# Adjacency staging moved into the unused part of the output accumulator, with double-buffered turned blocks during most of the first head

A Trainium2 kernel in raw Bass, reviewed for correctness before it was run.

## The reference

~~~python
import numpy as np
import jax
import jax.numpy as jnp
def _softmax(x, axis=-1):
    return jax.nn.softmax(x, axis=axis)
def _gelu(x):
    return jax.nn.gelu(x, approximate=True)
def _silu(x):
    return jax.nn.silu(x)
def _sigmoid(x):
    return jax.nn.sigmoid(x)
def _layernorm(x, axis=-1, eps=1e-05):
    m = jnp.mean(x, axis=axis, keepdims=True)
    v = jnp.var(x, axis=axis, keepdims=True)
    return (x - m) / jnp.sqrt(v + eps)
def _scatter_add(tgt, idx, src, axis=0):
    return tgt.at[idx].add(src)
def _segment_sum(src, seg, n):
    return jax.ops.segment_sum(src, seg, n)
kernel_name = 'mk_adj_resnorm_d1_adj_r2_cd0312'
def setup_inputs(seed: int=0):
    np.random.seed(seed)
    _w = jnp.asarray
    def _rec_inputs():
        import jax
        import jax.numpy as jnp
        _gk = jax.random.key(seed)
        x = -0.000929 + 1 * jax.random.normal(jax.random.fold_in(_gk, 1), (2048, 256), jnp.float32)
        _a = jax.random.bernoulli(jax.random.fold_in(_gk, 2), 0.00390625, (2048, 2048))
        _af = _a.astype(jnp.float32)
        _af = _af * jax.random.uniform(jax.random.fold_in(_gk, 3), (2048, 2048), jnp.float32, 0.05, 5.22011)
        adj = _af
        return (x, adj)
    x, adj = _rec_inputs()
    def _L0_gnn_setup():
        import jax, jax.numpy as jnp
        import numpy as np
        N = 1024
        HID = 256
        H = 8
        key = jax.random.key(seed)
        ks = jax.random.split(key, 8)
        x = jax.random.normal(ks[0], (N, HID), dtype=jnp.float32)
        sp = jax.random.normal(ks[1], (N, N), dtype=jnp.float32)
        zero_mask = jax.random.uniform(ks[2], (N, N)) < 0.2
        spatial_encoding = jnp.where(zero_mask, 0.0, sp)
        edge_encoding = jax.random.normal(ks[3], (N, N), dtype=jnp.float32)
        s = 1.0 / np.sqrt(HID)
        Wq = jax.random.normal(ks[4], (HID, HID * H), dtype=jnp.float32) * s
        Wk = jax.random.normal(ks[5], (HID, HID * H), dtype=jnp.float32) * s
        Wv = jax.random.normal(ks[6], (HID, HID * H), dtype=jnp.float32) * s
        Wout = jax.random.normal(ks[7], (HID * H, HID), dtype=jnp.float32) * (1.0 / np.sqrt(HID * H))
        return {'x': x, 'spatial_encoding': spatial_encoding, 'edge_encoding': edge_encoding, 'Wq': Wq, 'Wk': Wk, 'Wv': Wv, 'Wout': Wout}
    _L0_gnn_all = _L0_gnn_setup()
    _L0_gnn_in = {k: v for k, v in _L0_gnn_all.items() if k in ('Wq', 'Wk', 'Wv', 'Wout')}
    del _L0_gnn_all
    return {'x': x, 'adj': adj, 'L0_gnn_Wq': _L0_gnn_in['Wq'], 'L0_gnn_Wk': _L0_gnn_in['Wk'], 'L0_gnn_Wv': _L0_gnn_in['Wv'], 'L0_gnn_Wout': _L0_gnn_in['Wout']}
def reference(x, adj, L0_gnn_Wq, L0_gnn_Wk, L0_gnn_Wv, L0_gnn_Wout):
    import jax
    import jax.numpy as jnp
    def _L0_gnn_ref(x, spatial_encoding, edge_encoding, Wq, Wk, Wv, Wout):
        import jax, jax.numpy as jnp
        import numpy as np
        N = 1024
        HID = 256
        H = 8
        n, d = x.shape
        h = Wq.shape[1] // d
        scale = d ** (-0.5)
        q = (x @ Wq).reshape(h, n, d)
        k = (x @ Wk).reshape(h, n, d)
        v = (x @ Wv).reshape(h, n, d)
        a = jnp.einsum('hnd,hmd->hnm', q, k) * scale
        a = a + spatial_encoding + edge_encoding
        mask = spatial_encoding == 0.0
        a = jnp.where(mask, -1000000.0, a)
        a = jax.nn.softmax(a, axis=-1)
        a = jnp.where(mask, 0.0, a)
        out = jnp.einsum('hnm,hmd->hnd', a, v)
        out = out.transpose(1, 0, 2).reshape(n, h * d)
        return out @ Wout
    x = _layernorm(x + _L0_gnn_ref(x, adj, adj, L0_gnn_Wq, L0_gnn_Wk, L0_gnn_Wv, L0_gnn_Wout), axis=-1)
    return x
_drawn_inputs = setup_inputs
def setup_inputs(seed=0):
    import zlib
    import numpy as np
    out = dict(_drawn_inputs(seed))
    spreads = {}
    factors = {}
    for name, (base, spread) in spreads.items():
        noise = np.random.default_rng([zlib.crc32(name.encode()), seed]).standard_normal(out[name].shape)
        drawn = base * np.exp(spread * noise) if base else spread * noise
        out[name] = jnp.asarray(drawn.astype(out[name].dtype))
    for name, factor in factors.items():
        out[name] = (out[name] * factor).astype(out[name].dtype)
    return out
~~~

## The kernel before

This version passed the check below.

~~~python
from contextlib import ExitStack
import concourse.bass as bass
from concourse import mybir
F32 = mybir.dt.float32
F32R = mybir.dt.float32r
U8 = mybir.dt.uint8
ALU = mybir.AluOpType
ACT = mybir.ActivationFunctionType
AX_X = mybir.AxisListType.X
P = 128
BANK = 512
HI, LO = 0, 1
BIG = 2.0 ** 100
FLOOR = -1.0e6
NO_FLOOR = -(2.0 ** 120)
LOWEST = -3.0e38
EPS = 1e-5
QUAD, QUADS = 32, 4
LAG = 3
RING = 6
SLOTS = 5
def graph_attention_layernorm(nc, x, adj, wq, wk, wv, wout, out):
    N, D = x.shape
    H = wq.shape[1] // D
    C = N // (N // H)
    R = N // H
    KC = D // P
    HALVES = R // P
    TILES = C * HALVES
    BANKS = N // BANK
    TPB = BANK // P
    CHUNKS = N // P
    ALL = H * TILES
    SCALE = float(D) ** -0.5
    assert C == H and KC == 2 and HALVES == 2 and BANKS == 4 and BANK == KC * R and TILES == 16
    with ExitStack() as ctx:
        def sem(name):
            return ctx.enter_context(nc.semaphore(name))
        def sbuf(name, shape, dt=F32, where=ctx):
            return where.enter_context(nc.sbuf_tensor(name, shape, dt))
        m_dram = nc.dram_tensor("m_dram", [TILES, P, N], F32, kind="Internal").ap()
        y_acc = sbuf("y_acc", [P, TILES, D])
        ident = sbuf("ident", [P, P])
        k_split = sbuf("k_split", [P, 2, KC, N], F32R)
        v_split = sbuf("v_split", [P, CHUNKS, 2, D], F32R)
        q_split = [sbuf(f"q_split{i}", [P, 2, KC, R], F32R) for i in range(2)]
        vt_split = [sbuf(f"vt_split{i}", [P, 2, KC, R], F32R) for i in range(2)]
        before = ExitStack()
        raw_places = []
        for i in range(SLOTS + 1):
            sbuf(f"high_place{i}", [P, KC, D], where=before)
            raw_places.append(sbuf(f"raw_w{i}", [P, KC, D], where=before))
        sbuf("high_place_x", [P, HALVES, D], where=before)
        raw_x = sbuf("raw_x", [P, HALVES, D], where=before)
        raw_slot, raw_wout = raw_places[:SLOTS], raw_places[SLOTS]
        before.close()
        w_slot = [sbuf(f"w_slot{i}", [P, 2, KC, D], F32R) for i in range(SLOTS)]
        w_out = sbuf("w_out", [P, 2, KC, D], F32R)
        x_t = sbuf("x_t", [P, 2, KC, R], F32R)
        m_sb = [sbuf(f"m_sb{i}", [P, N]) for i in range(2)]
        t_p = sbuf("t_p", [P, N])
        blocks = [sbuf(f"blocks{i}", [P, N]) for i in range(2)]
        p_turned = sbuf("p_turned", [P, N])
        p_split = [sbuf(f"p_split{i}", [P, 2, N], F32R) for i in range(2)]
        ONE_PLACE = TILES - 2
        adj_place = [blocks[1][:, i * BANK:(i + 1) * BANK] for i in range(BANKS)]
        def turned_place(tau):
            return blocks[(tau - ONE_PLACE + 1) % 2 if tau >= ONE_PLACE else 0]
        def turned_before(tau):
            return tau - 1 if tau < ONE_PLACE else tau - 2 if tau > ONE_PLACE else None
        by_pool, by_dve = {}, {}
        for a in range(TILES * BANKS):
            t, q = divmod(a, BANKS)
            kind = by_pool if q in ((2,) if t == 0 else (1, 2, 3)) else by_dve
            kind[a] = len(kind) + 1
        zero_mark = [sbuf(f"zero_mark{i}", [P, BANK], U8) for i in range(3)]
        small = sbuf("small", [P, 180])
        taken = [0]
        def part_of_small(n):
            taken[0] += n
            return small[:, taken[0] - n:taken[0]]
        maxima = part_of_small(TILES * (BANKS + 1)).rearrange("p (t b) -> p t b", t=TILES)
        neg_max, row_sum, floor_exp, rdenom, count, no_mask = (part_of_small(TILES) for _ in range(6))
        chunk_count = part_of_small(BANKS)
        ln = sbuf("ln", [P, 144])
        bn = ln[:, 0:6]
        mean_var = ln[:, 8:8 + 2 * TILES].rearrange("p (t s) -> p t s", s=2)
        var_eps, std, rstd, newton, inv = (ln[:, 64 + i * TILES:64 + (i + 1) * TILES] for i in range(5))
        y_bank = [ctx.enter_context(nc.psum_tensor(f"y_bank{i}", [P, BANK], F32)) for i in range(2)]
        bank = [ctx.enter_context(nc.psum_tensor(f"bank{i}", [P, BANK], F32)) for i in range(RING)]
        ident_filled, ident_ready = sem("ident_filled"), sem("ident_ready")
        x_loaded = sem("x_loaded")
        w_loaded = [sem(f"w_loaded{i}") for i in range(SLOTS)]
        w_hi, w_lo = sem("w_hi"), sem("w_lo")
        wout_loaded, wout_hi, wout_lo = sem("wout_loaded"), sem("wout_hi"), sem("wout_lo")
        y_loaded = [sem(f"y_loaded{i}") for i in range(2)]
        projected, proj_hi = sem("projected"), sem("proj_hi")
        scores_done = sem("scores_done")
        emptied = [sem(f"emptied{i}") for i in range(RING)]
        max_ready, exp_done, floor_done = sem("max_ready"), sem("exp_done"), sem("floor_done")
        turned = sem("turned")
        shuffled = [sem(f"shuffled{i}") for i in range(QUADS)]
        p_hi, p_lo = sem("p_hi"), sem("p_lo")
        denom_ready, rdenom_ready = sem("denom_ready"), sem("rdenom_ready")
        y_done, y_half, y_added = sem("y_done"), sem("y_half"), sem("y_added")
        adj_loaded = [sem(f"adj_loaded{i}") for i in range(4)]
        marked, m_scaled, m_by_pool, m_by_dve = sem("marked"), sem("m_scaled"), sem("m_by_pool"), sem("m_by_dve")
        counted, floor_part, floors = sem("counted"), sem("floor_part"), sem("floors")
        m_stored = [sem(f"m_stored{i}") for i in range(2)]
        m_loaded = [sem(f"m_loaded{i}") for i in range(2)]
        bn_ready, mv_ready, ln_var, ln_std = sem("bn_ready"), sem("mv_ready"), sem("ln_var"), sem("ln_std")
        ln_step, normed, stored = sem("ln_step"), sem("normed"), sem("stored")
        adj_rows = adj.rearrange("(f p c) j -> c f p j", f=HALVES, c=C)
        x_pairs = x.rearrange("(f p c) e -> c p f e", f=HALVES, c=C)
        out_tokens = out.rearrange("(f p c) e -> f p c e", f=HALVES, c=C)
        y_tokens = y_acc[:].rearrange("p (c f) e -> p f c e", f=HALVES)
        TERMS = [(a, b, k) for k in range(KC) for a, b in ((HI, HI), (HI, LO), (LO, HI))]
        home, nth, fills = {}, {}, [0] * RING
        def give_home(key):
            r = len(home) % RING
            fills[r] += 1
            home[key] = (r, fills[r])
            if key[0] != "s":
                nth[key] = len(nth)
        w_order = {}
        def in_order(key):
            give_home(key)
            if key[0] in ("k", "q", "vt"):
                w_order[key] = len(w_order)
        LAST_Q = 2 * (C - 2)
        TURN_X = LAST_Q + 1
        FIRST_V = {(0, 3): (("vt", 0), ("vt", 1)), (1, 0): (("v", 0), ("vt", 2)), (1, 1): (("v", 1), ("vt", 3)),
                   (1, 2): (("v", 2), ("vt", 4)), (1, 3): (("v", 3), ("vt", 5)), (2, 0): (("v", 4), ("vt", 6)),
                   (2, 1): (("v", 5), ("vt", 7)), (2, 2): (("v", 6),), (2, 3): (("v", 7),)}
        LATER_V = {(1, 2): (("vt", 0),), (1, 3): (("vt", 1),), (2, 0): (("v", 0), ("vt", 2), ("v", 1), ("vt", 3)),
                   (2, 1): (("v", 2), ("vt", 4)), (2, 2): (("v", 3), ("vt", 5)), (2, 3): (("v", 4), ("vt", 6)),
                   (3, 0): (("v", 5), ("vt", 7)), (3, 1): (("v", 6), ("v", 7))}
        FIRST_K = {(0, 0): (4, 5), (0, 1): (6, 7)}
        NEXT_K = {(TILES - 1, 0): (0,), (TILES - 1, 1): (1, 2), (TILES - 1, 2): (3, 4), (TILES - 1, 3): (5, 6)}
        def due(tau, b):
            h, t = divmod(tau, TILES)
            if h >= H:
                return
            for c in FIRST_K.get((t, b), ()) if h == 0 else ((C - 1,) if (t, b) == (0, 0) else ()):
                yield "k", h, c
            if t % 2 == 0 and t <= LAST_Q and b == (2 if tau == 0 else 1):
                yield "q", h, t // 2 + 1
            for kind, c in (LATER_V if h else FIRST_V).get((t, b), ()):
                yield kind, h, c
            if h + 1 < H:
                if (t, b) == (TURN_X, 3):
                    yield "x", h + 1
                if (t, b) == (TILES - 2, 2):
                    yield "q", h + 1, 0
                for c in NEXT_K.get((t, b), ()):
                    yield "k", h + 1, c
        START = (("k", 0, 0), ("k", 0, 1), ("q", 0, 0), ("k", 0, 2), ("k", 0, 3))
        in_order(("x", 0))
        for key in START:
            in_order(key)
        for tau in range(ALL):
            for b in range(BANKS):
                in_order(("s", tau, b))
                for key in due(tau, b):
                    in_order(key)
        w_keys = list(w_order)
        W_FROM = {"k": wk, "q": wq, "vt": wv}
        LAST_TILES = ALL - 2
        EARLY_NORM = TILES - 4
        NORM_PARTS = [slice(0, EARLY_NORM), slice(EARLY_NORM, TILES - 2), slice(TILES - 2, TILES)]
        FIRST_NORM = slice(0, 3)
        def q_slot(h, c):
            return q_split[(h * C + c) % 2]
        def halves(bank_ap):
            return bank_ap[:].rearrange("p (o r) -> p o r", o=2)
        def place_of(key, part):
            kind, h = key[0], key[1]
            if kind == "x":
                return x_t[:, part]
            if kind == "k":
                return k_split[:, part, :, key[2] * R:(key[2] + 1) * R]
            if kind == "q":
                return q_slot(h, key[2])[:, part]
            if kind == "vt":
                return vt_split[key[2] % 2][:, part]
            return v_split[:, key[2] * HALVES:(key[2] + 1) * HALVES, part, :]
        def w_of(key):
            return w_slot[w_order[key] % SLOTS]
        def w_columns(n):
            kind, _, c = w_keys[n]
            return W_FROM[kind].rearrange("(k p) n -> p k n", p=P)[:, :, c * D:(c + 1) * D]
        def rows_of(w, h):
            return w[h * R:(h + 1) * R, :].rearrange("(a p) e -> p a e", p=P)
        def quad(i):
            return slice(i * QUAD, (i + 1) * QUAD)
        def m_piece(a):
            t, q = divmod(a, BANKS)
            rows = BANK // C
            return m_sb[t % 2][:].rearrange("p (c r) -> p c r", c=C)[:, :, q * rows:(q + 1) * rows]
        def moved_by_sync(tau):
            return QUADS - 1 if tau < ALL - 1 else QUADS // 2
        def by_chunk(ap):
            return ap.rearrange("p (j i b) -> p j i b", i=QUADS, b=QUAD)
        with nc.Block() as block:
            @block.sync
            def _(sp):
                def load_x(h):
                    if h:
                        sp.wait_ge(projected, nth["q", h - 1, C - 1] + 1)
                    sp.dma_start(raw_x[:], rows_of(x, h)).then_inc(x_loaded, 16)
                def load_w(n):
                    sp.dma_start(raw_slot[n % SLOTS][:], w_columns(n)).then_inc(w_loaded[n % SLOTS], 16)
                def load_wout(h):
                    if h:
                        sp.wait_ge(projected, nth["v", h - 1, C - 1] + 1)
                    sp.dma_start(raw_wout[:], rows_of(wout, h)).then_inc(wout_loaded, 16)
                def m_of(a):
                    if a in by_pool:
                        sp.wait_ge(m_by_pool, by_pool[a])
                    else:
                        sp.wait_ge(m_by_dve, by_dve[a])
                def load_adj(t, q):
                    if t >= TILES:
                        return
                    if t:
                        m_of((t - 1) * BANKS + q)
                    sp.dma_start(adj_place[q], adj_rows[t // 2, t % 2][:, q * BANK:(q + 1) * BANK]
                                 ).then_inc(adj_loaded[q], 16)
                def store_m(t):
                    for a in (t * BANKS, t * BANKS + 2, t * BANKS + 3):
                        m_of(a)
                    if t >= 2:
                        sp.wait_ge(m_stored[t % 2], 16 * (t // 2))
                    sp.dma_start(m_dram[t], m_sb[t % 2][:]).then_inc(m_stored[t % 2], 16)
                def load_y(c):
                    if c >= 2:
                        sp.wait_ge(y_loaded[c % 2], 16 * (c // 2))
                    sp.dma_start(y_acc[:, c * HALVES:(c + 1) * HALVES], x_pairs[c]).then_inc(y_loaded[c % 2], 16)
                def shuffle(tau, i):
                    if i == 0:
                        sp.wait_ge(turned, tau + 1)
                    if tau:
                        sp.wait_ge(p_lo, 4 * (tau - 1) + i + 1)
                    for j in range(moved_by_sync(tau)):
                        sp.dma_start(p_turned[quad(j), i * BANK:(i + 1) * BANK],
                                     turned_place(tau)[quad(i), j * BANK:(j + 1) * BANK]).then_inc(shuffled[i], 16)
                load_x(0)
                load_w(1)
                load_adj(0, 0)
                load_w(2)
                load_w(3)
                load_adj(0, 1)
                load_w(4)
                load_adj(0, 2)
                load_adj(0, 3)
                load_wout(0)
                for q in range(BANKS):
                    load_adj(1, q)
                for tau in range(ALL + 1):
                    h, t = divmod(tau, TILES)
                    if h == 0:
                        store_m(t)
                        load_adj(t + 2, 0)
                        if t % 2:
                            load_y(t // 2)
                    for i in range(QUADS):
                        if tau:
                            shuffle(tau - 1, i)
                        if i == 1 and t == LAST_Q and h + 1 < H:
                            load_x(h + 1)
                    if h == 0:
                        for q in range(1, BANKS):
                            load_adj(t + 2, q)
                    if t == 5 and h + 1 < H:
                        load_wout(h + 1)
                def store_out(first, stop):
                    for f in range(HALVES):
                        sp.dma_start(out_tokens[f][:, first:stop], y_tokens[:, f, first:stop]).then_inc(stored, 16)
                sp.wait_ge(normed, EARLY_NORM)
                store_out(0, EARLY_NORM // HALVES)
                sp.wait_ge(normed, TILES - 2)
                store_out(EARLY_NORM // HALVES, C - 1)
                for t in range(TILES - 2, TILES):
                    sp.wait_ge(normed, t + 1)
                    sp.dma_start(out_tokens[t % 2][:, t // 2], y_tokens[:, t % 2, t // 2]).then_inc(stored, 16)
                sp.wait_ge(stored, 16 * 3 * HALVES)
            @block.tensor
            def _(pe):
                def own(key):
                    r, fill = home[key]
                    if fill > 1:
                        pe.wait_ge(emptied[r], fill - 1)
                    return bank[r]
                def wait_emptied(key):
                    r, fill = home[key]
                    pe.wait_ge(emptied[r], fill)
                def project(key, left, right):
                    dst = own(key)
                    for o in range(2):
                        for i, (a, b, k) in enumerate(TERMS):
                            mm = nc.tensor.matmul(dst[:, o * R:(o + 1) * R], left[:, a, k, o * P:(o + 1) * P],
                                                  right[:, b, k, :], start=(i == 0), stop=(i == len(TERMS) - 1))
                    mm.then_inc(projected, 1)
                def project_x(key):
                    wait_emptied(("x", key[1]))
                    pe.wait_ge(w_lo, w_order[key] + 1)
                    project(key, w_of(key), x_t)
                def project_v(key):
                    kind, h, c = key
                    pe.wait_ge(wout_lo, h + 1)
                    wait_emptied(("vt", h, c))
                    project(key, vt_split[c % 2], w_out)
                def turn_x(h):
                    dst = own(("x", h))
                    pe.wait_ge(x_loaded, 16 * (h + 1))
                    for kc in range(KC):
                        for f in range(HALVES):
                            mm = nc.tensor.transpose(dst[:, kc * R + f * P:kc * R + (f + 1) * P],
                                                     raw_x[:, f, kc * P:(kc + 1) * P], ident[:])
                    mm.then_inc(projected, 1)
                def scores(tau, b):
                    h, t = divmod(tau, TILES)
                    f = t % 2
                    dst = own(("s", tau, b))
                    q = q_slot(h, t // 2)
                    if b == 0 and f == 0:
                        wait_emptied(("q", h, t // 2))
                    if t == 0:
                        wait_emptied(("k", h, 2 * b))
                        wait_emptied(("k", h, 2 * b + 1))
                    for i, (a, kk, k) in enumerate(TERMS):
                        mm = nc.tensor.matmul(dst[:], q[:, a, k, f * P:(f + 1) * P],
                                              k_split[:, kk, k, b * BANK:(b + 1) * BANK],
                                              start=(i == 0), stop=(i == len(TERMS) - 1))
                    mm.then_inc(scores_done, 1)
                def values(tau, g):
                    h, t = divmod(tau, TILES)
                    y = y_bank[tau % 2]
                    if g == 0:
                        pe.wait_ge(p_lo, 4 * (tau + 1))
                        if tau >= 2:
                            pe.wait_ge(y_added, tau - 1)
                    if t == 0:
                        wait_emptied(("v", h, 2 * g))
                        wait_emptied(("v", h, 2 * g + 1))
                    chunks = range(TPB * g, TPB * (g + 1))
                    for j in chunks:
                        nc.tensor.matmul(y[:], p_split[tau % 2][:, HI, j * P:(j + 1) * P],
                                         v_split[:, j].rearrange("p s d -> p (s d)"), start=(j == 0), stop=False)
                    for j in chunks:
                        mm = nc.tensor.matmul(y[:, 0:D], p_split[tau % 2][:, LO, j * P:(j + 1) * P],
                                              v_split[:, j, HI], start=False, stop=(j == CHUNKS - 1))
                    if g == BANKS - 1:
                        mm.then_inc(y_done, 1)
                pe.wait_ge(ident_ready, 1)
                turn_x(0)
                for key in START:
                    project_x(key)
                for tau in range(ALL + LAG):
                    for g in range(BANKS):
                        if tau < ALL:
                            scores(tau, g)
                        if LAG <= tau < LAST_TILES or tau >= ALL:
                            values(tau - LAG, g)
                        for key in due(tau, g):
                            if key[0] == "x":
                                turn_x(key[1])
                            elif key[0] == "v":
                                project_v(key)
                            else:
                                project_x(key)
                    if LAST_TILES <= tau < ALL:
                        for g in range(BANKS):
                            values(tau - LAG, g)
            @block.gpsimd
            def _(pool):
                nc.gpsimd.memset(t_p[:, 0:P], 1.0).then_inc(ident_filled, 1)
                pool.wait_ge(ident_filled, 1)
                nc.gpsimd.affine_select(out=ident[:], in_=t_p[:, 0:P], compare_op=ALU.is_equal, fill=0.0, base=0,
                                        pattern=[[-1, P]], channel_multiplier=1).then_inc(ident_ready, 1)
                split = [0]
                def lo_w(upto):
                    while split[0] < min(upto, len(w_keys)):
                        n = split[0]
                        split[0] = n + 1
                        w = w_slot[n % SLOTS]
                        pool.wait_ge(w_hi, n + 1)
                        nc.gpsimd.tensor_tensor(w[:, LO], raw_slot[n % SLOTS][:], w[:, HI].bitcast(F32),
                                                ALU.subtract).then_inc(w_lo, 1)
                def lo_wout(h):
                    pool.wait_ge(wout_hi, h + 1)
                    nc.gpsimd.tensor_tensor(w_out[:, LO], raw_wout[:], w_out[:, HI].bitcast(F32),
                                            ALU.subtract).then_inc(wout_lo, 1)
                def lo_p(tau, i):
                    hi, lo = (by_chunk(p_split[tau % 2][:, part])[:, :, i, :] for part in (HI, LO))
                    pool.wait_ge(p_hi, 4 * tau + i + 1)
                    nc.gpsimd.tensor_tensor(lo, p_turned[:, i * BANK:(i + 1) * BANK].rearrange(
                        "p (j b) -> p j b", b=QUAD), hi.bitcast(F32), ALU.subtract).then_inc(p_lo, 1)
                def add_adj(t, q):
                    a = t * BANKS + q
                    pool.wait_ge(m_scaled, by_pool[a])
                    nc.gpsimd.tensor_tensor(m_piece(a), m_piece(a), adj_place[q].rearrange("p (r c) -> p c r", c=C),
                                            ALU.add).then_inc(m_by_pool, 1)
                lo_w(3)
                for key in START:
                    lo_w(w_order[key] + 4)
                    if key == START[2]:
                        add_adj(0, 2)
                for tau in range(ALL + LAG):
                    t = tau % TILES
                    for b in range(BANKS):
                        if 2 <= tau < ALL + 2 and b < 2:
                            lo_p(tau - 2, 2 * b)
                            if tau < ALL + 1:
                                lo_p(tau - 2, 2 * b + 1)
                        if tau + 1 < TILES and b:
                            add_adj(t + 1, b)
                        for key in due(tau, b):
                            if key in w_order:
                                lo_w(w_order[key] + 3)
                        if t == 0 and tau < ALL and b == (1 if tau == 0 else BANKS - 1):
                            lo_wout(tau // TILES)
            @block.scalar
            def _(act):
                split = [0]
                def hi_w(upto):
                    while split[0] < min(upto, len(w_keys)):
                        n = split[0]
                        split[0] = n + 1
                        w = w_slot[n % SLOTS]
                        act.wait_ge(w_loaded[n % SLOTS], 16 * (n // SLOTS + 1))
                        nc.scalar.activation(w[:, HI], raw_slot[n % SLOTS][:], ACT.Copy).then_inc(w_hi, 1)
                def load_w(n):
                    if n < len(w_keys):
                        if n >= SLOTS:
                            act.wait_ge(projected, nth[w_keys[n - SLOTS]] + 1)
                        act.dma_start(raw_slot[n % SLOTS][:], w_columns(n)).then_inc(w_loaded[n % SLOTS], 16)
                def hi_wout(h):
                    act.wait_ge(wout_loaded, 16 * (h + 1))
                    nc.scalar.activation(w_out[:, HI], raw_wout[:], ACT.Copy).then_inc(wout_hi, 1)
                def hi_of(key):
                    act.wait_ge(projected, nth[key] + 1)
                    nc.scalar.activation(place_of(key, HI), halves(bank[home[key][0]]), ACT.Copy,
                                         scale=SCALE / 2 if key[0] == "q" else 1.0).then_inc(proj_hi, 1)
                def exp_tile(tau):
                    t = tau % TILES
                    act.wait_ge(max_ready, tau + 1)
                    nc.scalar.activation(t_p[:], t_p[:], ACT.Exp, bias=neg_max[:, t:t + 1], scale=1.0,
                                         accum_out=row_sum[:, t:t + 1]).then_inc(exp_done, 1)
                    nc.scalar.activation(floor_exp[:, t:t + 1], maxima[:, t, BANKS:BANKS + 1], ACT.Exp,
                                         bias=neg_max[:, t:t + 1], scale=1.0).then_inc(floor_done, 1)
                def hi_p(tau, i):
                    if i == 0 and tau >= 2:
                        act.wait_ge(y_done, tau - 1)
                    act.wait_ge(shuffled[i], 64 * (tau + 1))
                    nc.scalar.activation(by_chunk(p_split[tau % 2][:, HI])[:, :, i, :],
                                         p_turned[:, i * BANK:(i + 1) * BANK].rearrange("p (j b) -> p j b", b=QUAD),
                                         ACT.Copy).then_inc(p_hi, 1)
                def sqrt_of(part, tiles):
                    act.wait_ge(ln_var, part + 1)
                    nc.scalar.activation(std[:, tiles], var_eps[:, tiles], ACT.Sqrt).then_inc(ln_std, 1)
                def load_m(tau):
                    if tau < TILES + 2:
                        act.wait_ge(m_stored[tau % 2], 16 * TILES // 2)
                    act.dma_start(m_sb[tau % 2][:], m_dram[tau % TILES]).then_inc(m_loaded[tau % 2], 16)
                def scale_mark(t, q):
                    a = t * BANKS + q
                    if t >= 2:
                        act.wait_ge(m_stored[t % 2], 16 * (t // 2))
                        act.wait_ge(max_ready, t - 1)
                    act.wait_ge(marked, a + 1)
                    nc.scalar.activation(m_piece(a), zero_mark[q % 2][:].rearrange("p (r c) -> p c r", c=C), ACT.Copy,
                                         scale=-BIG).then_inc(m_scaled, 1)
                def shuffle(tau, i):
                    if i == 0:
                        act.wait_ge(turned, tau + 1)
                    if tau:
                        act.wait_ge(p_lo, 4 * (tau - 1) + i + 1)
                    for j in range(moved_by_sync(tau), QUADS):
                        act.dma_start(p_turned[quad(j), i * BANK:(i + 1) * BANK],
                                      turned_place(tau)[quad(i), j * BANK:(j + 1) * BANK]).then_inc(shuffled[i], 16)
                load_w(0)
                hi_w(1)
                hi_of(("x", 0))
                hi_w(3)
                for key in START:
                    hi_of(key)
                    load_w(w_order[key] + SLOTS)
                    hi_w(w_order[key] + 4)
                    if key == START[2]:
                        scale_mark(0, 2)
                for tau in range(ALL + LAG):
                    h, t = divmod(tau, TILES)
                    if 1 <= tau <= ALL:
                        exp_tile(tau - 1)
                    if TILES <= tau + 1 < ALL:
                        load_m(tau + 1)
                    for b in range(BANKS):
                        if 2 <= tau < ALL + 2 and b < 2:
                            hi_p(tau - 2, 2 * b)
                            hi_p(tau - 2, 2 * b + 1)
                        if tau + 1 < TILES and b:
                            scale_mark(t + 1, b)
                        for key in due(tau, b):
                            hi_of(key)
                            if key in w_order:
                                load_w(w_order[key] + SLOTS)
                                hi_w(w_order[key] + 3)
                        if tau == ALL and b == 1:
                            sqrt_of(0, NORM_PARTS[0])
                        if 1 <= tau <= ALL and b == 2:
                            for i in range(QUADS):
                                shuffle(tau - 1, i)
                        if t == 0 and tau < ALL and b == (1 if tau == 0 else BANKS - 1):
                            hi_wout(h)
                sqrt_of(1, NORM_PARTS[1])
                sqrt_of(2, NORM_PARTS[2])
            @block.vector
            def _(dve):
                def lo_of(key):
                    r = home[key][0]
                    dve.wait_ge(proj_hi, nth[key] + 1)
                    hi = place_of(key, HI).bitcast(F32)
                    if key[0] == "q":
                        nc.vector.scalar_tensor_tensor(out=place_of(key, LO), in0=halves(bank[r]), scalar=SCALE / 2,
                                                       in1=hi, op0=ALU.mult, op1=ALU.subtract
                                                       ).then_inc(emptied[r], 1)
                    else:
                        nc.vector.tensor_tensor(place_of(key, LO), halves(bank[r]), hi, ALU.subtract
                                                ).then_inc(emptied[r], 1)
                def score(tau, b):
                    r, t = home["s", tau, b][0], tau % TILES
                    dve.wait_ge(scores_done, BANKS * tau + b + 1)
                    if b == 0 and tau >= TILES:
                        dve.wait_ge(m_loaded[tau % 2], 16 * (tau // 2 - TILES // 2 + 1))
                    if b == 0 and tau:
                        dve.wait_ge(turned, tau)
                    if tau < TILES and b == 0:
                        dve.wait_ge(m_by_pool, max(n for a, n in by_pool.items() if a // BANKS == tau))
                        dve.wait_ge(m_by_dve, max(n for a, n in by_dve.items() if a // BANKS == tau))
                    nc.vector.tensor_tensor_reduce(out=t_p[:, b * BANK:(b + 1) * BANK], in0=bank[r][:],
                                                   in1=m_sb[tau % 2][:, b * BANK:(b + 1) * BANK], scale=2.0,
                                                   scalar=LOWEST, op0=ALU.add, op1=ALU.max,
                                                   accum_out=maxima[:, t, b:b + 1]).then_inc(emptied[r], 1)
                def row_max(tau):
                    t = tau % TILES
                    for b in range(BANKS):
                        r, fill = home["s", tau, b]
                        dve.wait_ge(emptied[r], fill)
                    if tau < TILES:
                        dve.wait_ge(floors, tau + 1)
                    nc.vector.tensor_reduce(neg_max[:, t:t + 1], maxima[:, t], AX_X, ALU.max,
                                            negate=True).then_inc(max_ready, 1)
                def turn(tau):
                    if tau and turned_before(tau) is not None:
                        for i in range(QUADS):
                            dve.wait_ge(shuffled[i], 64 * (turned_before(tau) + 1))
                    elif tau:
                        dve.wait_ge(m_by_pool, len(by_pool))
                        dve.wait_ge(m_by_dve, len(by_dve))
                    dve.wait_ge(exp_done, tau + 1)
                    nc.vector.transpose(turned_place(tau)[:].rearrange("p (q j b) -> p j q b", q=QUADS, b=QUAD),
                                        t_p[:].rearrange("p (j q b) -> p j q b", q=QUADS, b=QUAD)
                                        ).then_inc(turned, 1)
                def denominator(tau):
                    t = tau % TILES
                    dve.wait_ge(floor_done, tau + 1)
                    nc.vector.scalar_tensor_tensor(out=row_sum[:, t:t + 1], in0=floor_exp[:, t:t + 1],
                                                   scalar=count[:, t:t + 1], in1=row_sum[:, t:t + 1],
                                                   op0=ALU.mult, op1=ALU.add).then_inc(denom_ready, 1)
                    dve.wait_ge(denom_ready, tau + 1)
                    nc.vector.reciprocal(rdenom[:, t:t + 1], row_sum[:, t:t + 1]).then_inc(rdenom_ready, 1)
                def add_y(tau):
                    t = tau % TILES
                    y = y_acc[:, t, :]
                    if tau < TILES and t % HALVES == 0:
                        dve.wait_ge(y_loaded[t // HALVES % 2], 16 * (t // HALVES // 2 + 1))
                    dve.wait_ge(rdenom_ready, tau + 1)
                    dve.wait_ge(y_done, tau + 1)
                    nc.vector.scalar_tensor_tensor(out=y, in0=y_bank[tau % 2][:, 0:D], scalar=rdenom[:, t:t + 1], in1=y,
                                                   op0=ALU.mult, op1=ALU.add).then_inc(y_half, 1)
                    dve.wait_ge(y_half, tau + 1)
                    nc.vector.scalar_tensor_tensor(out=y, in0=y_bank[tau % 2][:, D:2 * D], scalar=rdenom[:, t:t + 1],
                                                   in1=y, op0=ALU.mult, op1=ALU.add).then_inc(y_added, 1)
                def build(t, q):
                    a = t * BANKS + q
                    mark = zero_mark[q % 2 if a in by_pool else 2]
                    dve.wait_ge(adj_loaded[q], 16 * (t + 1))
                    if t:
                        dve.wait_ge(counted, t)
                    if a in by_pool and by_pool[a] > 2:
                        dve.wait_ge(m_scaled, by_pool[a] - 1)
                    if a in by_dve and by_dve[a] > 1:
                        dve.wait_ge(m_by_dve, by_dve[a] - 1)
                    nc.vector.tensor_scalar(mark[:], adj_place[q], 0.0, None, ALU.is_equal, ALU.add,
                                            accum_out=chunk_count[:, q:q + 1]).then_inc(marked, 1)
                    if a in by_dve:
                        if t >= 2:
                            dve.wait_ge(m_stored[t % 2], 16 * (t // 2))
                        dve.wait_ge(marked, a + 1)
                        nc.vector.scalar_tensor_tensor(
                            out=m_piece(a), in0=mark[:].rearrange("p (r c) -> p c r", c=C), scalar=-BIG,
                            in1=adj_place[q].rearrange("p (r c) -> p c r", c=C),
                            op0=ALU.mult, op1=ALU.add).then_inc(m_by_dve, 1)
                    if q == BANKS - 1:
                        dve.wait_ge(marked, a + 1)
                        nc.vector.tensor_reduce(count[:, t:t + 1], chunk_count, AX_X, ALU.add).then_inc(counted, 1)
                        dve.wait_ge(counted, t + 1)
                        nc.vector.tensor_scalar(no_mask[:, t:t + 1], count[:, t:t + 1], 0.0, NO_FLOOR,
                                                ALU.is_equal, ALU.mult).then_inc(floor_part, 1)
                        dve.wait_ge(floor_part, t + 1)
                        nc.vector.tensor_scalar(maxima[:, t, BANKS:BANKS + 1], no_mask[:, t:t + 1], FLOOR, None,
                                                ALU.add).then_inc(floors, 1)
                def moments(t):
                    dve.wait_ge(y_added, (H - 1) * TILES + t + 1)
                    if t:
                        dve.wait_ge(mv_ready, t)
                    nc.vector.bn_stats(bn, y_acc[:, t, :]).then_inc(bn_ready, 1)
                    dve.wait_ge(bn_ready, t + 1)
                    nc.vector.bn_aggr(mean_var[:, t, :], bn).then_inc(mv_ready, 1)
                def all_vars(part, tiles):
                    dve.wait_ge(mv_ready, tiles.stop)
                    nc.vector.tensor_scalar(var_eps[:, tiles], mean_var[:, tiles, 1], EPS, None,
                                            ALU.add).then_inc(ln_var, 1)
                def inverse_std(part, tiles):
                    dve.wait_ge(ln_std, part + 1)
                    nc.vector.reciprocal(rstd[:, tiles], std[:, tiles]).then_inc(ln_step, 1)
                    dve.wait_ge(ln_step, 5 * part + 1)
                    nc.vector.tensor_tensor(newton[:, tiles], rstd[:, tiles], rstd[:, tiles],
                                            ALU.mult).then_inc(ln_step, 1)
                    dve.wait_ge(ln_step, 5 * part + 2)
                    nc.vector.tensor_tensor(inv[:, tiles], newton[:, tiles], var_eps[:, tiles],
                                            ALU.mult).then_inc(ln_step, 1)
                    dve.wait_ge(ln_step, 5 * part + 3)
                    nc.vector.tensor_scalar(newton[:, tiles], inv[:, tiles], -0.5, 1.5, ALU.mult,
                                            ALU.add).then_inc(ln_step, 1)
                    dve.wait_ge(ln_step, 5 * part + 4)
                    nc.vector.tensor_tensor(inv[:, tiles], newton[:, tiles], rstd[:, tiles],
                                            ALU.mult).then_inc(ln_step, 1)
                    dve.wait_ge(ln_step, 5 * part + 5)
                def normalise(tiles):
                    for t in range(tiles.start, tiles.stop):
                        nc.vector.tensor_scalar(y_acc[:, t, :], y_acc[:, t, :], mean_var[:, t, 0:1], inv[:, t:t + 1],
                                                ALU.subtract, ALU.mult).then_inc(normed, 1)
                def lo_p(tau, i):
                    hi, lo = (by_chunk(p_split[tau % 2][:, part])[:, :, i, :] for part in (HI, LO))
                    dve.wait_ge(p_hi, 4 * tau + i + 1)
                    nc.vector.tensor_tensor(lo, p_turned[:, i * BANK:(i + 1) * BANK].rearrange(
                        "p (j b) -> p j b", b=QUAD), hi.bitcast(F32), ALU.subtract).then_inc(p_lo, 1)
                lo_of(("x", 0))
                for q in range(BANKS):
                    build(0, q)
                    lo_of(START[q])
                lo_of(START[BANKS])
                for tau in range(ALL + LAG + 1):
                    t = tau % TILES
                    if tau == ALL:
                        turn(tau - 1)
                    if tau > LAG:
                        add_y(tau - LAG - 1)
                        if tau - LAG - 1 >= (H - 1) * TILES:
                            moments((tau - LAG - 1) % TILES)
                    if tau + 1 < TILES:
                        build(t + 1, 0)
                    if 1 <= tau < ALL:
                        turn(tau - 1)
                    for b in range(BANKS):
                        if tau < ALL:
                            score(tau, b)
                            if b == 0 and tau:
                                denominator(tau - 1)
                            if b == BANKS - 1:
                                row_max(tau)
                            if tau + 1 < TILES and b < BANKS - 1:
                                build(t + 1, b + 1)
                        for key in due(tau, b):
                            lo_of(key)
                    if tau == ALL - 1:
                        all_vars(0, NORM_PARTS[0])
                    if tau == ALL:
                        denominator(tau - 1)
                        inverse_std(0, NORM_PARTS[0])
                    if tau == ALL + 1:
                        normalise(FIRST_NORM)
                        lo_p(ALL - 1, 1)
                        lo_p(ALL - 1, 3)
                        all_vars(1, NORM_PARTS[1])
                        normalise(slice(FIRST_NORM.stop, EARLY_NORM))
                        inverse_std(1, NORM_PARTS[1])
                        normalise(NORM_PARTS[1])
                all_vars(2, NORM_PARTS[2])
                inverse_std(2, NORM_PARTS[2])
                normalise(NORM_PARTS[2])
_INS = ["x", "adj", "L0_gnn_Wq", "L0_gnn_Wk", "L0_gnn_Wv", "L0_gnn_Wout"]
def kernel(**inputs):
    import numpy as _np
    import concourse.bacc as _bacc
    from concourse.bass_utils import run_bass_kernel_spmd as _run
    nc = _bacc.Bacc("TRN2", target_bir_lowering=False, num_devices=1)
    arrays, args = {}, []
    for name in _INS:
        a = _np.ascontiguousarray(inputs[name])
        arrays[f"in_{name}_dram"] = a
        args.append(nc.dram_tensor(f"in_{name}_dram", a.shape, mybir.dt.from_np(a.dtype), kind="ExternalInput").ap())
    args.append(nc.dram_tensor("out_0_dram", inputs["x"].shape, F32, kind="ExternalOutput").ap())
    graph_attention_layernorm(nc, *args)
    r = _run(nc, [arrays], core_ids=[0])
    return r.results[0]["out_0_dram"]
~~~

## The change

During the first head the adjacency quarters were staged in `blocks[1]`, which left the transposed probabilities a single buffer. The change stages them in the rows of `y_acc` that do not yet hold `x`, so that `blocks` can be double-buffered for the first nine tiles. From tile 12 the upper two quarters move back to `blocks[1]`, because `y_acc[:, 8:12]` must then take its `x` rows. The loads of `x` into `y_acc` are rescheduled through `Y_LOADS` to follow the last use of each staging place.

~~~diff
--- before.py
+++ after.py
@@ -61,14 +61,23 @@
         t_p = sbuf("t_p", [P, N])
         blocks = [sbuf(f"blocks{i}", [P, N]) for i in range(2)]
         p_turned = sbuf("p_turned", [P, N])
         p_split = [sbuf(f"p_split{i}", [P, 2, N], F32R) for i in range(2)]
-        ONE_PLACE = TILES - 2
-        adj_place = [blocks[1][:, i * BANK:(i + 1) * BANK] for i in range(BANKS)]
+        Y_FILLS = TILES - 4
+        ONE_PLACE, TWO_PLACES = Y_FILLS - 3, TILES - 2
+        def adj_place(t, q):
+            if q < 2 or t < Y_FILLS:
+                first = Y_FILLS + 2 * q if q < 2 else Y_FILLS - 4 + 2 * (q - 2)
+                return y_acc[:, first:first + 2, :].rearrange("p t d -> p (t d)")
+            return blocks[1][:, (q - 2) * BANK:(q - 1) * BANK]
         def turned_place(tau):
-            return blocks[(tau - ONE_PLACE + 1) % 2 if tau >= ONE_PLACE else 0]
+            return blocks[0 if ONE_PLACE <= tau < TWO_PLACES else tau % 2 if tau < ONE_PLACE else (tau + 1) % 2]
         def turned_before(tau):
-            return tau - 1 if tau < ONE_PLACE else tau - 2 if tau > ONE_PLACE else None
+            if tau < ONE_PLACE:
+                return tau - 2 if tau >= 2 else None
+            if tau < TWO_PLACES:
+                return tau - 1
+            return tau - 2 if tau > TWO_PLACES else None
         by_pool, by_dve = {}, {}
         for a in range(TILES * BANKS):
             t, q = divmod(a, BANKS)
             kind = by_pool if q in ((2,) if t == 0 else (1, 2, 3)) else by_dve
@@ -165,8 +174,10 @@
                     in_order(key)
         w_keys = list(w_order)
         W_FROM = {"k": wk, "q": wq, "vt": wv}
         LAST_TILES = ALL - 2
+        ALL_M = TILES * BANKS
+        Y_LOADS = {1: (0,), 3: (1,), 5: (2,), 7: (3,), Y_FILLS - 1: (4, 5), TILES - 1: (6, 7)}
         EARLY_NORM = TILES - 4
         NORM_PARTS = [slice(0, EARLY_NORM), slice(EARLY_NORM, TILES - 2), slice(TILES - 2, TILES)]
         FIRST_NORM = slice(0, 3)
         def q_slot(h, c):
@@ -221,11 +232,14 @@
                         sp.wait_ge(m_by_dve, by_dve[a])
                 def load_adj(t, q):
                     if t >= TILES:
                         return
-                    if t:
+                    if t and not (t == Y_FILLS and q >= 2):
                         m_of((t - 1) * BANKS + q)
-                    sp.dma_start(adj_place[q], adj_rows[t // 2, t % 2][:, q * BANK:(q + 1) * BANK]
+                    elif t:
+                        for i in range(QUADS):
+                            sp.wait_ge(shuffled[i], 64 * (ONE_PLACE - 1))
+                    sp.dma_start(adj_place(t, q), adj_rows[t // 2, t % 2][:, q * BANK:(q + 1) * BANK]
                                  ).then_inc(adj_loaded[q], 16)
                 def store_m(t):
                     for a in (t * BANKS, t * BANKS + 2, t * BANKS + 3):
                         m_of(a)
@@ -234,8 +248,12 @@
                     sp.dma_start(m_dram[t], m_sb[t % 2][:]).then_inc(m_stored[t % 2], 16)
                 def load_y(c):
                     if c >= 2:
                         sp.wait_ge(y_loaded[c % 2], 16 * (c // 2))
+                    if c * HALVES >= Y_FILLS:
+                        m_of(ALL_M - BANKS + (c - Y_FILLS // HALVES))
+                    elif c * HALVES >= Y_FILLS - 4:
+                        m_of((Y_FILLS - 1) * BANKS + 2 + c - (Y_FILLS - 4) // HALVES)
                     sp.dma_start(y_acc[:, c * HALVES:(c + 1) * HALVES], x_pairs[c]).then_inc(y_loaded[c % 2], 16)
                 def shuffle(tau, i):
                     if i == 0:
                         sp.wait_ge(turned, tau + 1)
@@ -260,10 +278,11 @@
                     h, t = divmod(tau, TILES)
                     if h == 0:
                         store_m(t)
                         load_adj(t + 2, 0)
-                        if t % 2:
-                            load_y(t // 2)
+                        if t in Y_LOADS:
+                            for c in Y_LOADS[t]:
+                                load_y(c)
                     for i in range(QUADS):
                         if tau:
                             shuffle(tau - 1, i)
                         if i == 1 and t == LAST_Q and h + 1 < H:
@@ -398,9 +417,9 @@
                         "p (j b) -> p j b", b=QUAD), hi.bitcast(F32), ALU.subtract).then_inc(p_lo, 1)
                 def add_adj(t, q):
                     a = t * BANKS + q
                     pool.wait_ge(m_scaled, by_pool[a])
-                    nc.gpsimd.tensor_tensor(m_piece(a), m_piece(a), adj_place[q].rearrange("p (r c) -> p c r", c=C),
+                    nc.gpsimd.tensor_tensor(m_piece(a), m_piece(a), adj_place(t, q).rearrange("p (r c) -> p c r", c=C),
                                             ALU.add).then_inc(m_by_pool, 1)
                 lo_w(3)
                 for key in START:
                     lo_w(w_order[key] + 4)
@@ -551,12 +570,12 @@
                         dve.wait_ge(floors, tau + 1)
                     nc.vector.tensor_reduce(neg_max[:, t:t + 1], maxima[:, t], AX_X, ALU.max,
                                             negate=True).then_inc(max_ready, 1)
                 def turn(tau):
-                    if tau and turned_before(tau) is not None:
+                    if turned_before(tau) is not None:
                         for i in range(QUADS):
                             dve.wait_ge(shuffled[i], 64 * (turned_before(tau) + 1))
-                    elif tau:
+                    elif tau == TWO_PLACES:
                         dve.wait_ge(m_by_pool, len(by_pool))
                         dve.wait_ge(m_by_dve, len(by_dve))
                     dve.wait_ge(exp_done, tau + 1)
                     nc.vector.transpose(turned_place(tau)[:].rearrange("p (q j b) -> p j q b", q=QUADS, b=QUAD),
@@ -591,17 +610,17 @@
                     if a in by_pool and by_pool[a] > 2:
                         dve.wait_ge(m_scaled, by_pool[a] - 1)
                     if a in by_dve and by_dve[a] > 1:
                         dve.wait_ge(m_by_dve, by_dve[a] - 1)
-                    nc.vector.tensor_scalar(mark[:], adj_place[q], 0.0, None, ALU.is_equal, ALU.add,
+                    nc.vector.tensor_scalar(mark[:], adj_place(t, q), 0.0, None, ALU.is_equal, ALU.add,
                                             accum_out=chunk_count[:, q:q + 1]).then_inc(marked, 1)
                     if a in by_dve:
                         if t >= 2:
                             dve.wait_ge(m_stored[t % 2], 16 * (t // 2))
                         dve.wait_ge(marked, a + 1)
                         nc.vector.scalar_tensor_tensor(
                             out=m_piece(a), in0=mark[:].rearrange("p (r c) -> p c r", c=C), scalar=-BIG,
-                            in1=adj_place[q].rearrange("p (r c) -> p c r", c=C),
+                            in1=adj_place(t, q).rearrange("p (r c) -> p c r", c=C),
                             op0=ALU.mult, op1=ALU.add).then_inc(m_by_dve, 1)
                     if q == BANKS - 1:
                         dve.wait_ge(marked, a + 1)
                         nc.vector.tensor_reduce(count[:, t:t + 1], chunk_count, AX_X, ALU.add).then_inc(counted, 1)
~~~

## The check

The check is the build for the chip, then a run in the instruction-level simulator with its race detector on. The run must end, and the outputs must be finite and agree with the reference within bounds. The ways it can end:

A. it passes
B. a data race: two accesses to the same memory (SBUF, PSUM or DRAM) that nothing orders, a PSUM bank conflict among them
C. a semaphore race: a wait that different increments can meet, or an increment or clear that is not ordered with a wait and can change what the wait sees
D. deadlock or hang: instructions wait on each other for ever, whether the build finds the cycle, the simulator stops, or the run times out
E. NaN or inf turns up in an output or on the way
F. wrong values: finite, but they differ from the reference by more than the check allows
G. a read of memory that was never written or still holds another tile's data, or an access out of bounds
H. the build refuses the kernel: no space, an operand or instruction that the hardware rules do not allow, or a check of the builder such as low-precision accumulation
I. the chip stops the program with an error

## The review, before the run

The constants are TILES=16, BANKS=4, `Y_FILLS`=12, `ONE_PLACE`=9, `TWO_PLACES`=14.

**Staging places in `y_acc`.** q=0 uses tiles 12–13 and q=1 uses tiles 14–15 for every t. q=2 uses tiles 8–9 and q=3 uses tiles 10–11 while t<12.
- `load_y(4)` and `load_y(5)` wait `m_of(46)` and `m_of(47)`, which are t=11, q=2 and q=3. These are the last readers.
- `load_y(6)` and `load_y(7)` wait `m_of(60)` and `m_of(61)`, the last readers of q=0 and q=1.
- `m_of` follows both reads of a place: the mark, and then the pool or DVE add. Safe.
- `add_y(8)` runs in DVE trip 12 and waits `y_loaded[0]` ≥ 48, which is c=0, 2, 4. `add_y(12)` runs in trip 16 and waits 64. The counts match.

**Turned blocks.** Tiles 0–8 alternate 0,1,…,0. Tiles 9–13 use block 0, tile 14 uses block 1, tile 15 uses block 0.
- `turned_before` gives tau-2, then tau-1, then none at 14, then tau-2. Each names the previous user of the same block.
- Tile 14 waits for all of `m_by_pool` and `m_by_dve`, which covers staging in `blocks[1]`.
- `load_adj(12, 2)` and `load_adj(12, 3)` wait `shuffled[i]` ≥ 64*8, that is shuffles 0–7. Tile 7 was the last in block 1. The data are safe.

**Deadlock.** The new sync waits at trips 11 and 15 concern builds from DVE trips 10 and 14, all issued without needing those loads. `store_m` already waits for nearly the same pieces. Safe.

**Shapes and space.** `y_acc[:, first:first + 2, :].rearrange("p t d -> p (t d)")` merges contiguous dimensions into 512 columns. No allocation grows. PSUM and numerics are unchanged.

**`adj_loaded[q]`, the least trusted place.** Formerly every `load_adj(t, q)` with t>0 waited `m_of((t - 1) * BANKS + q)`. That protected the place. It also proved the previous DMA on `adj_loaded[q]` complete, since DVE had passed `dve.wait_ge(adj_loaded[q], 16 * (t + 1))` before building that piece.

For t=12 and q≥2 this wait is now replaced:

`if t and not (t == Y_FILLS and q >= 2):`

The replacement waits on `shuffled`, which says nothing of `load_adj(11, 2)`. Other orderings that might cover it:
- Sync trip 9 issues `load_adj(11, 2)` and `load_adj(11, 3)` after its shuffles.
- Sync trip 10 waits for the t=10 pieces in `store_m`, `m_of(44)` for `load_adj(12, 0)`, `turned` ≥ 10, `p_lo` up to 36, and `m_of(45)` for `load_adj(12, 1)`.
- DVE trip 10 runs `build(11, 0)`, `turn(9)`, `score(10, 0)`, `build(11, 1)`, `score(10, 1)`, `build(11, 2)`.
- So everything sync waits for comes from `build(11, 1)` or earlier. Only `build(11, 2)` observes `adj_loaded[2]` ≥ 192.

Nothing therefore orders the completion of `load_adj(11, 2)` before the issue of `load_adj(12, 2)`. Both add 16 to `adj_loaded[2]`, which is proven only to 176. The wait for 192 in `build(11, 2)` can be met by either DMA, or by a mixture. The same holds for q=3, where `build(11, 3)` comes still later.

Being on one queue does not help. The Trainium skill's "DMA: Bandwidth & Descriptors" says completion is not FIFO per issuing engine, and that two DMAs in flight on one semaphore can fill each other's count. The kernel guards elsewhere against exactly this: `load_y` waits `y_loaded[c % 2]` though its places are disjoint.

In practice the t=11 load was issued a whole trip earlier and will probably have landed, so values would likely be right. A detector that goes by ordering should still object.

The remaining doubt is whether it treats DMAs of one queue as ordered. Every earlier reuse of a DMA semaphore with an intermediate wait was ordered explicitly or transitively, so the old pass gives no sign of such leniency.

Chances: A 27%, B 7%, C 60%, D 2%, E 0.5%, F 1%, G 1%, H 1%, I 0.5%.

Forecast: C

## The result

The version failed with a semaphore race.

~~~text
SemaphoreRace: SP (I-385) increments semaphore 141:adj_loaded2 from 192 to 208 and is not ordered after DVE (I-20960)'s wait for it >= 192, which can be met by SP (I-352) (incremented it to 192) and also by this update: on hardware the wait may pass after either.
~~~

## The repair

A later version passed the same check. Against the failing version:

~~~diff
--- before.py
+++ after.py
@@ -233,9 +233,9 @@
                 def load_adj(t, q):
                     if t >= TILES:
                         return
-                    if t and not (t == Y_FILLS and q >= 2):
+                    if t:
                         m_of((t - 1) * BANKS + q)
-                    elif t:
+                    if t == Y_FILLS and q >= 2:
                         for i in range(QUADS):
                             sp.wait_ge(shuffled[i], 64 * (ONE_PLACE - 1))
                     sp.dma_start(adj_place(t, q), adj_rows[t // 2, t % 2][:, q * BANK:(q + 1) * BANK]
~~~

## Why

The fault is in `load_adj`, in the branch that the change carved out for `t == Y_FILLS` and `q >= 2`:

`if t and not (t == Y_FILLS and q >= 2):`

For these two loads `m_of((t - 1) * BANKS + q)` was dropped, and waits on `shuffled` took its place. From t=12 these two quarters land in `blocks[1]` instead of `y_acc`. The old wait is therefore no longer needed to protect the destination, and the `shuffled` waits do protect it.

The dropped wait had a second job. It proved that DVE had passed its wait on the previous load of the same semaphore, because DVE's mark comes after `dve.wait_ge(adj_loaded[q], 16 * (t + 1))` and the add comes after the mark.

The numbers match the message. Each load adds 16 to `adj_loaded[q]`, so the load for t=11 brings `adj_loaded[2]` to 192 and the load for t=12 brings it to 208. DVE's wait for 192 is the one in `build(11, 2)`. Without `m_of(46)`, SP's load for t=12 may be issued while that wait is still pending, and increments of either DMA can then satisfy it.

SP's other waits do not reach far enough:
- SP issues the load at the end of its loop trip 10.
- The furthest `adj` piece it has waited for by then is `m_of(45)`, from `load_adj(12, 1)`. That rests on the mark in `build(11, 1)`.
- `turned` ≥ 10 rests on `turn(9)`, which DVE runs in its trip 10 before `build(11, 1)`.
- `p_lo` up to 36 is reached on Pool before its `add_adj(11, 1)`.
- In the same DVE trip, `build(11, 2)` comes after `build(11, 1)` and `score(10, 1)`. None of SP's waits before this load depends on it.

The repair makes the condition plain `if t:`, so `m_of` runs for every t>0. For the reported load this is `m_of(46)`, a wait on Pool's add of that piece. The add waits for ScalarE's `m_scaled`, ScalarE waits for `marked`, and the mark follows DVE's wait for 192. The increment from 192 to 208 is now ordered after the wait. This cures the fault rather than silencing the check, because two loads of one quarter can no longer be in flight on one semaphore.

Turning `elif t:` into `if t == Y_FILLS and q >= 2:` keeps the `shuffled` waits for the same two loads. They guard `blocks[1]` and do not remove the reported race.

The message names only `adj_loaded2`. By the code, the t=12 load of quarter 3 has the same gap, and the repair closes it too. No run shows quarter 3 reported by itself.

## On a chip

By the code and the skill page "DMA: Bandwidth & Descriptors" harm is possible: two DMAs in flight on one semaphore can reach the awaited count before the first has fully landed, so `build(11, 2)` could read a partly stale adjacency quarter. The t=11 load is issued a whole SP trip earlier, so it may nearly always have landed in time; no run shown settles how often it would go wrong.

## The review in hindsight

The review was right, in letter and in place. The deciding step was to ask what the replaced wait had proved besides protecting its buffer: "It also proved the previous DMA on `adj_loaded[q]` complete". It then listed SP's other waits in trip 10, leaving out only `store_m`'s wait on `m_stored` for an older store, and found that each comes from `build(11, 1)` or earlier.

Its figures, 192 awaited with only 176 proven, agree with the tool's 192 to 208. It also separated data safety in `blocks[1]` from semaphore safety, so the correct `shuffled` wait did not close the question. Its remaining doubt, whether the detector orders DMAs of one queue, was settled by the run for these two increments: both updates were issued by SP and the race was still reported.

## What to carry to other kernels

When a buffer moves and its reuse wait is replaced, list everything the old wait implied, including that the previous DMA on the same semaphore had been waited for. Disjoint destinations do not make it safe to start a second DMA on a semaphore while an intermediate wait is pending. For each DMA semaphore and each load n whose count a consumer waits for, check that the issue of load n+1 is ordered after the completion of load n or after the consumer's wait for load n, above all at the one trip where the buffer scheme switches.
